# A change to a kernel

A Trainium2 kernel in raw Bass. Each change is traced through the code before it is run; then its result is given, and at the end why.

## The inputs

From the reference program:

~~~python
kernel_name = 'mk_cond_seq_d4_seqx_r8_4a6dd3'
~~~

The reference program's inputs, by name, type and shape:

~~~text
x: float32 [32, 32, 144]
cond_1152: float32 [32, 144]
L0_cond_qkv_w: float32 [144, 432]
L0_cond_qkv_b: float32 [432]
L0_cond_proj_w: float32 [144, 144]
L0_cond_proj_b: float32 [144]
L0_cond_fc1_w: float32 [144, 576]
L0_cond_fc1_b: float32 [576]
L0_cond_fc2_w: float32 [576, 144]
L0_cond_fc2_b: float32 [144]
L0_cond_ada_w: float32 [144, 864]
L0_cond_ada_b: float32 [864]
L1_cond_w_qkv: float32 [144, 432]
L1_cond_b_qkv: float32 [432]
L1_cond_w_proj: float32 [144, 144]
L1_cond_b_proj: float32 [144]
L1_cond_qn_g: float32 [9]
L1_cond_qn_b: float32 [9]
L1_cond_kn_g: float32 [9]
L1_cond_kn_b: float32 [9]
L1_cond_w1: float32 [144, 576]
L1_cond_b1: float32 [576]
L1_cond_w2: float32 [576, 144]
L1_cond_b2: float32 [144]
L1_cond_w_ada: float32 [144, 864]
L1_cond_b_ada: float32 [864]
L2_cond_P: float32 [144, 64]
L2_cond_W: float32 [2016, 144]
L2_cond_b: float32 [2016]
L3_cond_W_qkv: float32 [144, 432]
L3_cond_b_qkv: float32 [432]
L3_cond_W_proj: float32 [144, 144]
L3_cond_b_proj: float32 [144]
L3_cond_W_fc1: float32 [144, 576]
L3_cond_b_fc1: float32 [576]
L3_cond_W_fc2: float32 [576, 144]
L3_cond_b_fc2: float32 [144]
L3_cond_W_ada: float32 [144, 864]
L3_cond_b_ada: float32 [864]
~~~

## The kernel

This version passes the check below. Parts that the changes do not touch are left out, as marked.

~~~python
from contextlib import ExitStack
from math import factorial
import numpy as np
import concourse.bass as bass
from concourse import mybir
F32 = mybir.dt.float32
ALU = mybir.AluOpType
ACT = mybir.ActivationFunctionType
AX = mybir.AxisListType
P = 128
SEQ, TOK, D = 32, 32, 144
T = SEQ * TOK // P
B = P // TOK
C = D // 2
HEADS, DH = 16, 9
HC = HEADS // 2
QKV = 3 * D
VW = DH + 1
G4 = 4
MLP = 4 * D
MC = 5
HT = T // 2
HTOK = HT * P
R = 64
PAIRS = SEQ // 2
SQUARINGS = 5
# ... lines 27 to 34 stand in the diff
    with ExitStack() as ctx:
        def sb(name, shape):
            return ctx.enter_context(nc.sbuf_tensor(name, shape, F32))
        def sem(name):
            return ctx.enter_context(nc.semaphore(name))
        ps = ctx.enter_context(nc.psum_tensor("ps", [P, 8, 512], F32))
# ... lines 41 to 60 left out
        rstd = sb("rstd", [P, T])
        veps = sb("veps", [P, T])
# ... lines 63 to 71 stand in the diff
        kscale = sb("kscale", [C, HC])
# ... lines 73 to 78 stand in the diff
        W = sb("W", [R, R])
        M = sb("M", [R, R])
# ... lines 81 to 84 left out
        dg = sb("dg", [R, 4])
# ... lines 86 to 89 left out
        U = sb("U", [C, 2, 2, R])
        sgn = sb("sgn", [P, R])
        EG = sb("EG", [P, 2, PAIRS, R])
        A, A2 = EG[:, 0], EG[:, 1]
        A3 = sb("A3", [P, PAIRS, R])
        EF = sb("EF", [P, 2, PAIRS, R])
        pol = EF[:, 1]
# ... lines 97 to 111 left out
        o_dram = nc.dram_tensor("o_scratch", (SEQ, HEADS, TOK, DH), F32, kind="Internal").ap()
        v_dram = nc.dram_tensor("v_scratch", (R, SEQ, R), F32, kind="Internal").ap()
# ... lines 114 to 120 stand in the diff
        gseq_ps, gseq_sb, gate_ps, gate_sb = sem("gseq_ps"), sem("gseq_sb"), sem("gate_ps"), sem("gate_sb")
        v_ps, v_sb = sem("v_ps"), sem("v_sb")
        dve = sem("dve")
        act_own = sem("act_own")
        pool_own = sem("pool_own")
        gram_ps, w_ready, bc_ps, m_ready = sem("gram_ps"), sem("w_ready"), sem("bc_ps"), sem("m_ready")
        lit_in, lit_ps, lit_sb, ut_ps, ut_ready, u_ps, u_sb = (
            sem(s) for s in ("lit_in", "lit_ps", "lit_sb", "ut_ps", "ut_ready", "u_ps", "u_sb"))
        diag_ready, isd_ready = sem("diag_ready"), sem("isd_ready")
        a_ready, ex_ps, ex_act, ex_dve = sem("a_ready"), sem("ex_ps"), sem("ex_act"), sem("ex_dve")
        stats_ready, rstd_ready, xn_ready = sem("stats_ready"), sem("rstd_ready"), sem("xn_ready")
        xnT_ps, mod_done = sem("xnT_ps"), sem("mod_done")
        qkv_ps, qkv_sb = sem("qkv_ps"), sem("qkv_sb")
        qk_xc, qk_sq, qk_ss, qk_rstd, qk_norm = (sem(s) for s in ("qk_xc", "qk_sq", "qk_ss", "qk_rstd", "qk_norm"))
        v_spread = sem("v_spread")
        qkT_ps, q_sb, k_sb, k_act, k_dve = sem("qkT_ps"), sem("q_sb"), sem("k_sb"), sem("k_act"), sem("k_dve")
        s_ps, max_done, sub_done, exp_done = sem("s_ps"), sem("max_done"), sem("sub_done"), sem("exp_done")
        pT_ps, pT_sb, o_ps, o_sb = sem("pT_ps"), sem("pT_sb"), sem("o_ps"), sem("o_sb")
        oT_ps, oT_sb, pr_ps, gated1, x_mid = sem("oT_ps"), sem("oT_sb"), sem("pr_ps"), sem("gated1"), sem("x_mid")
        qk_prod, heads_out, o_stored = sem("qk_prod"), sem("heads_out"), sem("o_stored")
        o_back = [sem("o_back0"), sem("o_back1")]
        h_ps, gelu_done, m_ps, gated2, x_end = sem("h_ps"), sem("gelu_done"), sem("m_ps"), sem("gated2"), sem("x_end")
        xT_ps, xT_sb, z_ps, z_sb, y_ps, y_sb, d_ps, x_rot = (
            sem(s) for s in ("xT_ps", "xT_sb", "z_ps", "z_sb", "y_ps", "y_sb", "d_ps", "x_rot"))
# ... lines 145 to 151 stand in the diff
        EX0, EX1 = (3, 4), (5, 6)
        K_ACT = 3
# ... lines 154 to 157 left out
        def _(sp):
            sp.dma_start(cT[:], cond_t).then_inc(ld_cond, 16)
            sp.dma_start(ident[:], eye).then_inc(ld_id, 16)
            sp.dma_start(neg_below[:], below).then_inc(ld_id, 16)
            sp.dma_start(adaw[:, 0], ada_w[0]).then_inc(ld_ada[0], 16)
# ... lines 163 to 179 left out
            for p in range(2):
                sp.dma_start(EG[R * p:R * p + R, 1], v_dram[:, p:SEQ:2, :]).then_inc(ld_v, 16)
            for t in range(T):
                sp.wait_ge(heads_out, t + 1)
                for b in range(B):
                    sp.dma_start(o_dram[B * t + b].rearrange("h t d -> t h d"),
                                 o_heads[TOK * b:TOK * b + TOK, t % 2].rearrange("p (h d) -> p h d", h=HEADS)
                                 ).then_inc(o_stored, 16)
                sp.wait_ge(o_stored, 16 * B * (t + 1))
                if t >= 2:
                    sp.wait_ge(oT_ps, t - 1)
# ... lines 191 to 198 stand in the diff
                sp.dma_start(out.rearrange("(t p) f -> p t f", p=P)[:, HT * h:HT * h + HT],
                             x[:, HT * h:HT * h + HT]).then_inc(stored, 16)
# ... lines 201 to 210 stand in the diff
                mm = pe.matmul(ps[0:R, 7, 0:R], Pm[:, kc, :], Pm[:, kc, :], start=kc == 0, stop=kc == 1)
            mm.then_inc(gram_ps, 1)
            def bcast_row(src, k):
                pe.matmul(ps[0:R, 7, 0:R], ident[0:R, k:k + 1].to_broadcast([R, R]), src[:, :],
# ... lines 215 to 234 left out
            def chain(steps):
                first, chain_at[0] = chain_at[0], min(chain_at[0] + steps, CHAIN)
                for j in range(first, chain_at[0]):
                    chain_step(j)
            def modulation(n):
# ... lines 240 to 242 left out
                w = adaw[:, n % 2]
                for i, kind in enumerate((0, 1, 3, 4)):
# ... lines 245 to 257 stand in the diff
                if i >= 3:
                    pe.wait_ge(gate_sb, i - 2)
# ... lines 260 to 262 left out
            def rotation_generators():
                pe.wait_ge(ld_rot, 16)
                for r in range(2):
                    for kc in range(2):
                        k = C + 1 - kc
                        for q in range(B):
                            col = (r * B + q) * 512
# ... lines 270 to 276 stand in the diff
                            m = (first ^ p) * 8 + i
# ... lines 278 to 286 stand in the diff
                return lambda row, m: buf[row, i, m, :]
            def expm(e):
                if e == 0:
                    pe.wait_ge(gate_sb, NB * T)
# ... lines 291 to 319 stand in the diff
                    pe.wait_ge(mod_done, 2 * i + h - 1)
                if i == 1:
                    pe.wait_ge(ex_act, 2 + SQUARINGS)
                    pe.wait_ge(sub_done, T)
                for t in range(HT * h, HT * h + HT):
                    for c in range(2):
                        mm = pe.transpose(ps[0:C, 2 * h + c, (t % HT) * P:(t % HT + 1) * P],
                                          xn[:, t, c * C:(c + 1) * C], ident[:, :])
                mm.then_inc(xnT_ps, 1)
            def rotate():
                pe.wait_ge(u_sb, 1)
                for h in range(2):
# ... lines 332 to 345 left out
                    for i in range(HT * B // 2):
                        for p in range(2):
                            b = HT * B * h + 2 * i + p
                            row = slice(R * p, R * p + R)
# ... lines 350 to 354 left out
                    for t in range(HT * h, HT * h + HT):
                        if t >= 2:
                            pe.wait_ge(x_rot, t - 1)
                        pe.matmul(ps[:, 6 + t % 2, 0:D], xn_y[0:R, (t % HT) * P:(t % HT + 1) * P], UT[:, :],
                                  start=True, stop=True).then_inc(d_ps, 1)
            for n in range(NB):
                s = n % 2
                if n == 0:
                    chain(CH_START)
                    pe.wait_ge(silu_done, 1)
# ... lines 365 to 374 stand in the diff
                    elif n >= 1:
                        pe.wait_ge(gelu_done, 2 * MC * n)
                        pe.wait_ge(gated2, T * n)
                        if n == 2:
                            pe.wait_ge(x_rot, T)
                    elif t == 1:
                        pe.wait_ge(gseq_sb, 1)
                    chunked(ps[:, 4 + t % 3, 0:QKV], lambda kc, k: xmT[0:k, kc, t * P:(t + 1) * P],
                            lambda kc, k: wq[0:k, s, kc, :]).then_inc(qkv_ps, 1)
# ... lines 384 to 396 left out
                def sum_products(t):
                    pe.wait_ge(qk_prod, t + 1)
                    if t < 2:
                        pe.wait_ge(v_sb, 2)
                    else:
                        pe.wait_ge(sub_done, t - 1)
                    for d in range(DH):
# ... lines 404 to 411 stand in the diff
                    if n == 1:
                        pe.wait_ge(qk_norm, p // 2 + 1)
# ... lines 414 to 442 left out
                def values(t):
# ... lines 444 to 455 left out
                def o_transpose(t):
                    if n == 0:
                        pe.wait_ge(o_back[t % 2], 16 * (t // 2 + 1))
                    else:
                        pe.wait_ge(o_sb, T * na + t + 1)
                    if n or t:
                        pe.wait_ge(gated1, T * n + t)
                    for c in range(2):
                        mm = pe.transpose(ps[0:C, O_BANK[n], c * P:(c + 1) * P], o[:, t % 2, c * C:(c + 1) * C], ident[:, :])
                    mm.then_inc(oT_ps, 1)
                def project(t):
                    pe.wait_ge(oT_sb, T * n + t + 1)
                    if t == 0:
# ... lines 469 to 487 stand in the diff
                        project(st - 4)
# ... lines 489 to 492 left out
                    chain(1)
                    if 0 <= st - 1 < T:
                        probs_transpose(st - 1)
                    if 0 <= st - 2 < T:
                        values(st - 2)
# ... lines 498 to 513 stand in the diff
                        pe.wait_ge(gated2, T * n + t - 1)
                    else:
                        pe.wait_ge(gated1, T * (n + 1))
                    for m in range(MC):
                        rows = P if m < MC - 1 else R + 1
                        mm = pe.matmul(ps[:, FC2_BANK[t % 2], 0:D], hT[0:rows, m, t * P:(t + 1) * P], w2[0:rows, s, m, :],
# ... lines 520 to 527 stand in the diff
                    fc2(t)
        @block.vector
        def _(v):
            own = [0]
            def link(ins):
                own[0] += 1
                ins.then_inc(dve, 1)
                v.wait_ge(dve, own[0])
# ... lines 536 to 541 stand in the diff
                src = ps[0:C, 6, 0:8 * SEQ].rearrange("p (k m) -> p k m", k=4)
                dst = mod[:, n].rearrange("p k c b -> p k (c b)")
                v.tensor_copy(dst[:, 0:4:2], src[:, 0:4:2])
                v.tensor_scalar(dst[:, 1:4:2], src[:, 1:4:2], 1.0, None, ALU.add).then_inc(ada_sb, 1)
# ... lines 546 to 592 left out
            def chain(steps):
                first, chain_at[0] = chain_at[0], min(chain_at[0] + steps, CHAIN)
                for j in range(first, chain_at[0]):
                    chain_step(j)
# ... lines 597 to 602 left out
            def add_eye(buf, c):
                for p in range(2):
                    ins = v.scalar_tensor_tensor(out=buf[R * p:R * p + R], in0=eye_p[p], scalar=c,
                                                 in1=buf[R * p:R * p + R], op0=ALU.mult, op1=ALU.add)
                return ins
            def expm(e):
                if e == 1:
                    v.wait_ge(ex_act, 1)
                    link(v.tensor_scalar(pol, A2, cf[8], None, ALU.mult))
                    link(v.scalar_tensor_tensor(out=pol, in0=A, scalar=cf[7], in1=pol, op0=ALU.mult, op1=ALU.add))
                    add_eye(pol, cf[6]).then_inc(ex_dve, 1)
                elif e == 2:
                    link(v.tensor_scalar(EF[:, 0], A2, cf[5], None, ALU.mult))
                    link(v.scalar_tensor_tensor(out=EF[:, 0], in0=A, scalar=cf[4], in1=EF[:, 0], op0=ALU.mult, op1=ALU.add))
                    link(add_eye(EF[:, 0], cf[3]))
                    v.wait_ge(ex_ps, 3)
                    v.scalar_tensor_tensor(out=halves(pol), in0=pair_banks(EX0), scalar=-1.0, in1=halves(EF[:, 0]),
                                           op0=ALU.mult, op1=ALU.add).then_inc(ex_dve, 1)
                elif e == 3:
                    v.wait_ge(ex_dve, 2)
                    link(v.scalar_tensor_tensor(out=EF[:, 0], in0=A2, scalar=cf[2], in1=A, op0=ALU.mult, op1=ALU.add))
                    link(add_eye(EF[:, 0], 1.0))
                    v.wait_ge(ex_ps, 4)
                    v.scalar_tensor_tensor(out=halves(EF[:, 0]), in0=pair_banks(EX1), scalar=-1.0, in1=halves(EF[:, 0]),
                                           op0=ALU.mult, op1=ALU.add).then_inc(ex_dve, 1)
                elif e == EXPM - 1:
                    v.wait_ge(ex_ps, 5 + 2 * SQUARINGS - 1)
                    link(v.tensor_copy(halves(A3[:]), pair_banks(EX0)))
                    add_eye(A3, -1.0).then_inc(ex_dve, 1)
            def ln_stats(i, h):
# ... lines 633 to 639 stand in the diff
                    v.wait_ge(x_mid, T * (i // 2) + HT * (h + 1))
                for t in range(HT * h, HT * h + HT):
                    ins = v.bn_stats(bn[:, t, :], x[:, t, :])
                link(ins)
                for t in range(HT * h, HT * h + HT):
                    ins = v.bn_aggr(mv[:, t, :], bn[:, t, :])
                ins.then_inc(stats_ready, 1)
            def ln_apply(i, h):
                v.wait_ge(rstd_ready, 2 * i + h + 1)
                if i >= 1:
                    v.wait_ge(xnT_ps, 2 * i + h - 1)
                for t in range(HT * h, HT * h + HT):
                    ins = v.tensor_scalar(xn[:, t, :], x[:, t, :], mv[:, t, 0:1], rstd[:, t:t + 1],
                                          ALU.subtract, ALU.mult)
                ins.then_inc(xn_ready, 1)
            def modulate(i, h):
                n, k = i // 2, 2 * (i % 2)
                if i == 0:
                    v.wait_ge(ada_sb, 1)
                v.wait_ge(xnT_ps, 2 * i + h + 1)
                b0 = HT * B * h
                dst = xmT[0:C, :, HTOK * h:HTOK * (h + 1)].rearrange("p c (b t) -> p c b t", t=TOK)
                scale = mod[:, n, k + 1, :, b0:b0 + HT * B].unsqueeze(3).to_broadcast([C, 2, HT * B, TOK])
                shift = mod[:, n, k, :, b0:b0 + HT * B].unsqueeze(3).to_broadcast([C, 2, HT * B, TOK])
                link(v.tensor_tensor(dst, ps[0:C, 2 * h:2 * h + 2, :].rearrange("p c (b t) -> p c b t", t=TOK),
                                     scale, ALU.mult))
                v.tensor_tensor(dst, dst, shift, ALU.add).then_inc(mod_done, 1)
            for n in range(NB):
                if n == 0:
                    v.wait_ge(gram_ps, 1)
                    v.tensor_copy(W[:], ps[0:R, 7, 0:R]).then_inc(w_ready, 1)
                    v.wait_ge(ld_id, 32)
                    chain(CH_START)
                    modulation(0)
                if n == 2:
# ... lines 675 to 686 stand in the diff
                    v.tensor_scalar(kscale[:], kmask[:], gb[:, 2:3], None, ALU.mult)
                    v.tensor_scalar(kbias[:], kmask[:], gb[:, 3:4], None, ALU.mult)
                    modulation(1)
                    modulation(2)
                    chain(CH_SPREAD)
                    v.wait_ge(ld_v, 32)
                    v.tensor_tensor(A, A2, sgn[:].unsqueeze(1).to_broadcast([P, PAIRS, R]), ALU.mult).then_inc(a_ready, 1)
                    v.wait_ge(a_ready, 1)
                if n == 1:
                    for h in range(2):
# ... lines 697 to 702 left out
                        link(v.tensor_reduce(by_head(qk_sum), qk, AX.X, ALU.add))
                        link(v.tensor_scalar(qk_mean[:], qk_sum[:], 1.0 / DH, None, ALU.mult))
                        v.tensor_tensor(qk, qk, over_head(qk_mean), ALU.subtract).then_inc(qk_xc, 1)
                        v.wait_ge(qk_sq, h + 1)
# ... lines 707 to 712 stand in the diff
                na = n - 1
                def spread_keys(p):
# ... lines 715 to 717 left out
                    for j in range(K_ACT, HC):
                        dst = kexp[0:C, p % 2, :, :, j, :]
                        src = kT[:].rearrange("p (c b t) -> p c b t", c=2, t=TOK)
                        if n == 1:
                            ins = v.tensor_scalar(dst, src, kscale[:, j:j + 1], kbias[:, j:j + 1], ALU.mult, ALU.add)
                        else:
                            ins = v.tensor_scalar(dst, src, kmask[:, j:j + 1], None, ALU.mult)
# ... lines 725 to 728 left out
                def shift_scores(t):
                    v.wait_ge(s_ps, T * n + t + 1)
                    s = by_head(ps[:, t % 2, :])
                    v.tensor_reduce(rowmax[:, t % 2, :], s, AX.X, ALU.max).then_inc(max_done, 1)
                    v.wait_ge(max_done, T * n + t + 1)
                    if na >= 0 and (na or t >= 2):
                        v.wait_ge(pT_ps, T * na + t - 1)
                    v.tensor_tensor(by_head(probs[:, t % 2, :]), s,
                                    rowmax[:, t % 2, :].unsqueeze(2).to_broadcast([P, HEADS, keys]),
                                    ALU.subtract).then_inc(sub_done, 1)
                def normalise(t):
# ... lines 740 to 744 left out
                    v.tensor_tensor(o[:, t % 2, :].rearrange("p (h d) -> p h d", h=HEADS), acc[:, :, 0:DH],
                                    rinv[:, t % 2, :].unsqueeze(2).to_broadcast([P, HEADS, DH]),
                                    ALU.mult).then_inc(o_sb, 1)
                def weigh_heads(t):
                    pr = by_head(probs[:, t % 2, :])
                    values = qkv[:, t, 2 * D:].rearrange("p (k d) -> p d k", k=HEADS)
                    v.wait_ge(exp_done, t + 1)
# ... lines 752 to 767 stand in the diff
                        v.wait_ge(gate_sb, T * NB)
                    if t >= 4:
                        v.wait_ge(x_mid, T * n + t - 3)
                    elif n:
                        v.wait_ge(x_end, T * n)
                    v.tensor_tensor(delta[:, t % 4, :], ps[:, O_BANK[n], 0:D], gates[:, n, t, 0, :],
                                    ALU.mult).then_inc(gated1, 1)
                def gate2(t):
# ... lines 776 to 778 left out
                    else:
# ... lines 780 to 798 stand in the diff
                    if 0 <= st - 4 < T:
                        gate1(st - 4)
                    if st < T:
                        shift_scores(st)
                    chain(1)
                    if st < T and st % 2 == 0 and st // 2 + 1 < T // 2:
                        spread_keys(st // 2 + 1)
# ... lines 806 to 833 stand in the diff
                if n == 2:
# ... lines 835 to 837 left out
            def pair_banks(banks):
# ... lines 839 to 841 left out
            def expm(e):
                if e == 0:
                    a.wait_ge(ex_ps, 1)
                    a.mul(halves(A2), pair_banks(EX0), -1.0).then_inc(ex_act, 1)
                elif e == 1:
                    a.wait_ge(ex_ps, 2)
                    a.copy(halves(A3[:]), pair_banks(EX1)).then_inc(ex_act, 1)
                elif e == 4:
                    a.wait_ge(ex_ps, 5)
                    a.copy(halves(EF[:, 1]), pair_banks(EX0)).then_inc(ex_act, 1)
                elif 5 <= e < EXPM - 1:
                    i = e - 5
                    dst = EG if i % 2 == 0 else EF
                    a.wait_ge(ex_ps, 5 + 2 * i + 1)
                    a.copy(halves(dst[:, 0]), pair_banks(EX0))
                    a.wait_ge(ex_ps, 5 + 2 * i + 2)
                    a.copy(halves(dst[:, 1]), pair_banks(EX1)).then_inc(ex_act, 1)
            for n in range(NB):
                if n == 2:
                    for h in range(2):
# ... lines 862 to 868 left out
                        ydst = xn_y[0:R].rearrange("p (i q t) -> p i q t", q=2, t=TOK)
# ... lines 870 to 875 stand in the diff
                        a.wait_ge(v_spread, 2)
                    a.copy(qkv[:, t, :], ps[:, 4 + t % 3, 0:QKV]).then_inc(qkv_sb, 1)
                    if n == 1 and t % HT == HT - 1:
                        h = t // HT
# ... lines 880 to 888 stand in the diff
                        a.wait_ge(v_ps, r + 1)
# ... lines 890 to 897 left out
                def spread(p, part):
                    if part == 0:
                        a.wait_ge(qkT_ps, 4 * na + p + 1)
                        dst = qT[:, :, 2 * p * P:2 * (p + 1) * P]
                        src = ps[0:C, 4, :].rearrange("p (c t) -> p c t", c=2)
# ... lines 903 to 913 left out
                    for j in (range(0, 1) if part == 0 else range(1, K_ACT)):
                        dst = kexp[0:C, p % 2, :, :, j, :]
                        src = kT[:].rearrange("p (c b t) -> p c b t", c=2, t=TOK)
                        if n == 1:
                            ins = a.activation(dst, src, ACT.Identity, bias=kbias[:, j:j + 1], scale=kscale[:, j:j + 1])
                        else:
                            ins = a.activation(dst, src, ACT.Copy, scale=kmask[:, j:j + 1])
# ... lines 921 to 931 left out
                def o_out(t):
                    a.wait_ge(oT_ps, T * n + t + 1)
                    if n or t >= 2:
                        a.wait_ge(pr_ps, T * n + t - 1)
                    a.copy(oT[0:C, t % 2], ps[0:C, O_BANK[n], 0:2 * P].rearrange("p (c t) -> p c t", c=2)).then_inc(oT_sb, 1)
# ... lines 937 to 949 stand in the diff
                    if 0 <= st - 1 < T:
# ... lines 951 to 955 left out
                for i in range(2 * MC):
                    h, m = divmod(i, MC)
                    a.wait_ge(h_ps, 2 * MC * n + i + 1)
# ... lines 959 to 964 left out
        def _(g):
            own = [0]
            def link(ins):
# ... lines 968 to 973 stand in the diff
                g.wait_ge(gated, T * n + t + 1)
                g.tensor_tensor(x[:, t, :], x[:, t, :], delta[:, t % 4, :], ALU.add).then_inc(done, 1)
            def ln_rstd(i, h):
                t = slice(HT * h, HT * h + HT)
                g.wait_ge(stats_ready, 2 * i + h + 1)
# ... lines 979 to 990 stand in the diff
                            g.wait_ge(s_ps, t - 1)
                        q_, k_ = (qkv[:, t, i * D:(i + 1) * D].rearrange("p (h d) -> p d h", h=HEADS) for i in range(2))
                        g.tensor_tensor(prod_slot[t % 2].rearrange("p (d h k) -> p d h k", d=DH, h=HEADS),
                                        q_.unsqueeze(3).to_broadcast([P, DH, HEADS, HEADS]),
                                        k_.unsqueeze(2).to_broadcast([P, DH, HEADS, HEADS]),
                                        ALU.mult).then_inc(qk_prod, 1)
                        if t >= 6:
                            add_delta(n, t - 6, gated1, x_mid)
                    g.wait_ge(st_v, 16 * 2 * B)
                    g.wait_ge(gate_ps, T * NB)
                    link(g.memset(vexp[:], 0.0))
# ... lines 1002 to 1017 stand in the diff
                    for b in range(B):
                        for q in range(G4):
                            src = qkv[TOK * b:TOK * b + TOK, HT * h:HT * h + HT, 2 * D:].rearrange(
                                "p t (g s d) -> p t g s d", g=4, s=G4)[:, :, :, q, :]
                            dst = vexp[TOK * q:TOK * q + TOK].rearrange(
# ... lines 1023 to 1034 stand in the diff
    o[0:C, 0], o[0:C, 1], o[C, 0] = w[0:C], w[C:D], b
    return o
# ... lines 1037 to 1061 left out
    scale = 2.0 ** -SQUARINGS
# ... lines 1063 to 1083 left out
~~~

## The check

Each version is built for the chip and then run in the instruction-level simulator with its race detector on. The run must end, and the outputs must be finite and agree with the reference within bounds. A version can fail by a data race, a semaphore race, a deadlock, NaN or inf, wrong values, a read of memory that it has not written, or a refusal by the build. The simulator fills memory that was never written with NaN and refuses most reads of bytes that still belong to an earlier tile.

## Change 1, to the kernel above

~~~diff
--- before.py
+++ after.py
@@ -27,8 +27,8 @@
 EPS, QK_EPS = 1e-6, 1e-5
 NB = 3
 CHAIN = 2 * R + 3
-CH_START, CH_QKV, CH_SPREAD, CH_SUM, CH_EXPM = 3, 2, 12, 3, 2
-ISD_TILE = 4
+CH_START, CH_QKV, CH_SPREAD, CH_SUM, CH_EXPM = 3, 2, 12, 4, 4
+ISD_TILE = (R - CH_START - CH_QKV * 4 - CH_SPREAD) // (CH_SUM + CH_EXPM) + 1
 EXPM = 5 + SQUARINGS
 def fused_blocks(nc, x_in, cond_t, ada_w, qkv_w, proj_w, fc1_w, fc2_w, qk_gb, rot_w, p_in, pt_in,
                  eye, head_mask, below, seq_mask, skew, out):
@@ -63,9 +63,9 @@
         qk_sum = sb("qk_sum", [P, 4 * 2 * HEADS])
         qk_mean = sb("qk_mean", [P, 4 * 2 * HEADS])
         qk_rs = sb("qk_rs", [P, 4 * 2 * HEADS])
-        wq = sb("wq", [C + 1, 2, 2, QKV])
-        wp = sb("wp", [C + 1, 2, 2, D])
-        w1 = sb("w1", [C + 1, 2, 2, MLP])
+        wq = sb("wq", [P, 2, 2, QKV])
+        wp = sb("wp", [P, 2, 2, D])
+        w1 = sb("w1", [P, 2, 2, MLP])
         w2 = sb("w2", [P, 2, MC, D])
         ident = sb("ident", [P, P])
         kmask = sb("kmask", [C, HC])
@@ -73,6 +73,7 @@
         kbias = sb("kbias", [C, HC])
         gb = sb("gb", [C, 4])
         half_neg = sb("half_neg", [P, 1])
+        qk_eps = sb("qk_eps", [P, 1])
         cT = sb("cT", [C, 2, SEQ])
         sT = sb("sT", [P, 2, SEQ])
         neg_below = sb("neg_below", [R, R])
@@ -114,7 +115,7 @@
         ld_const, ld_cond, ld_x, ld_p = sem("ld_const"), sem("ld_cond"), sem("ld_x"), sem("ld_p")
         ld_ada = [sem(f"ld_ada{n}") for n in range(NB)]
         ld_rot, ld_v, st_v = sem("ld_rot"), sem("ld_v"), sem("st_v")
-        ld_id = sem("ld_id")
+        ld_id, pads_set = sem("ld_id"), sem("pads_set")
         ld_wq = [sem(f"ld_wq{n}") for n in range(NB)]
         ld_w = [sem(f"ld_w{n}") for n in range(NB)]
         silu_done, ones_set, ada_ps, ada_sb = sem("silu_done"), sem("ones_set"), sem("ada_ps"), sem("ada_sb")
@@ -145,7 +146,6 @@
         stored = sem("stored")
         LNS = 2 * NB
         ATT = T + 4
-        ATT0 = T + 5
         FC2_BANK = (6, 3)
         SPREAD_BANK = (2, 3, 4)
         O_BANK = (2, 3, 3)
@@ -191,8 +191,8 @@
                 sp.dma_start(o[:, t % 2, :], o_dram.rearrange("n h t d -> (n h t d)").rearrange(
                     "(i p f) -> i p f", p=P, f=D)[t]).then_inc(o_back[t % 2], 16)
             sp.wait_ge(m_ps, T)
-            sp.dma_start(wq[:, 0], qkv_w[2]).then_inc(ld_wq[2], 16)
-            for w, src in ((wp, proj_w), (w1, fc1_w), (w2, fc2_w)):
+            sp.dma_start(wq[0:C + 1, 0], qkv_w[2]).then_inc(ld_wq[2], 16)
+            for w, src in ((wp[0:C + 1], proj_w), (w1[0:C + 1], fc1_w), (w2, fc2_w)):
                 sp.dma_start(w[:, 0], src[2]).then_inc(ld_w[2], 16)
             for h in range(2):
                 sp.wait_ge(x_end, T * (NB - 1) + HT * (h + 1))
@@ -201,10 +201,10 @@
             sp.wait_ge(stored, 32)
         @block.tensor
         def _(pe):
-            def chunked(dst, lhs, rhs, bias=True):
-                k = C + 1 if bias else C
-                pe.matmul(dst, lhs(0, k), rhs(0, k), start=True, stop=False)
-                return pe.matmul(dst, lhs(1, C), rhs(1, C), start=False, stop=True)
+            def chunked(dst, lhs, rhs, padded=True):
+                k0, k1 = (P, P) if padded else (C + 1, C)
+                pe.matmul(dst, lhs(0, k0), rhs(0, k0), start=True, stop=False)
+                return pe.matmul(dst, lhs(1, k1), rhs(1, k1), start=False, stop=True)
             pe.wait_ge(ld_id, 32)
             pe.wait_ge(ld_p, 32)
             for kc in range(2):
@@ -245,13 +245,14 @@
                     for c in range(2):
                         col = kind * D + c * C
                         mm = chunked(ps[0:C, 6, (2 * i + c) * SEQ:(2 * i + c + 1) * SEQ],
-                                     lambda kc, k: w[0:k, kc, col:col + C], lambda kc, k: sT[0:k, kc, :])
+                                     lambda kc, k: w[0:k, kc, col:col + C], lambda kc, k: sT[0:k, kc, :],
+                                     padded=False)
                 mm.then_inc(ada_ps, 1)
                 if n >= 1:
                     pe.wait_ge(gseq_sb, n)
                 for i, kind in enumerate((2, 5)):
                     mm = chunked(ps[0:SEQ, 5, i * D:(i + 1) * D], lambda kc, k: sT[0:k, kc, :],
-                                 lambda kc, k: w[0:k, kc, kind * D:(kind + 1) * D])
+                                 lambda kc, k: w[0:k, kc, kind * D:(kind + 1) * D], padded=False)
                 mm.then_inc(gseq_ps, 1)
             def spread_gates(i):
                 pe.wait_ge(gseq_sb, i // T + 1)
@@ -270,7 +271,7 @@
                             mm = pe.matmul(ps[32 * q:32 * q + 32, r, :], sT[0:k, kc, :], rotw[0:k, kc, col:col + 512],
                                            start=kc == 0, stop=kc == 1)
                     mm.then_inc(v_ps, 1)
-            def pair_products(banks, lhs, rhs):
+            def pair_products(banks, lhs, rhs, every):
                 for first in range(2):
                     for i in range(8):
                         for p in range(2):
@@ -278,9 +279,10 @@
                             row = slice(R * p, R * p + R)
                             mm = pe.matmul(ps[row, banks[m // 8], (m % 8) * R:(m % 8 + 1) * R],
                                            lhs(row, m), rhs(row, m), start=True, stop=True)
-                    if first == 0:
-                        chain(1)
+                        if (first * 8 + i + 1) % every == 0 and (first, i) != (1, 7):
+                            chain(1)
                 mm.then_inc(ex_ps, 1)
+                chain(1)
             def mat(buf):
                 return lambda row, m: buf[row, m, :]
             def half_of(buf, i):
@@ -291,29 +293,28 @@
                     pe.wait_ge(gseq_sb, NB)
                     pe.wait_ge(ada_sb, NB)
                     pe.wait_ge(a_ready, 1)
-                    pair_products(EX0, mat(A), mat(A))
+                    pair_products(EX0, mat(A), mat(A), 4)
                 elif e == 1:
                     pe.wait_ge(ex_act, 1)
-                    pair_products(EX1, mat(A2), mat(A))
+                    pair_products(EX1, mat(A2), mat(A), 4)
                 elif e == 2:
                     pe.wait_ge(ex_act, 2)
                     pe.wait_ge(ex_dve, 1)
-                    pair_products(EX0, mat(A3), mat(pol))
+                    pair_products(EX0, mat(A3), mat(pol), 4)
                 elif e == 3:
                     pe.wait_ge(ex_dve, 2)
-                    pair_products(EX1, mat(A3), mat(pol))
+                    pair_products(EX1, mat(A3), mat(pol), 4)
                 elif e == 4:
                     pe.wait_ge(ex_dve, 3)
-                    pair_products(EX0, half_of(EF, 0), lambda row, m: ident[row, row])
+                    pair_products(EX0, half_of(EF, 0), lambda row, m: ident[row, row], 4)
                 else:
                     i = e - 5
                     src = EF if i % 2 == 0 else EG
                     pe.wait_ge(ex_act, 3 + i)
-                    pair_products(EX0, half_of(src, 1), half_of(src, 0))
+                    every = 8 if i < SQUARINGS - 1 else 4
+                    pair_products(EX0, half_of(src, 1), half_of(src, 0), every)
                     if i < SQUARINGS - 1:
-                        pair_products(EX1, half_of(src, 0), half_of(src, 1))
-                if e < 5 or e == EXPM - 1:
-                    chain(CH_EXPM - 1)
+                        pair_products(EX1, half_of(src, 0), half_of(src, 1), every)
             def ln_transpose(i, h):
                 pe.wait_ge(xn_ready, 2 * i + h + 1)
                 if i >= 1:
@@ -365,10 +366,11 @@
                     modulation(0)
                 if n == 2:
                     rotate()
-                for h in range(2):
-                    ln_transpose(2 * n, h)
+                ln_transpose(2 * n, 0)
                 pe.wait_ge(ld_wq[n], 16)
                 for t in range(T):
+                    if t == 2:
+                        ln_transpose(2 * n, 1)
                     pe.wait_ge(mod_done, 4 * n + t // HT + 1)
                     if t >= 3:
                         pe.wait_ge(qkv_sb, T * n + t - 2)
@@ -404,8 +406,8 @@
                         mm = pe.matmul(ps[:, t % 2, 0:HEADS * HEADS], ident[:, :],
                                        prod_slot[t % 2][:, d * HEADS * HEADS:(d + 1) * HEADS * HEADS],
                                        start=d == 0, stop=d == DH - 1)
-                        if d % 3 == 1:
-                            chain(CH_SUM // 3)
+                        if d % 2 == 1:
+                            chain(CH_SUM // 4)
                     mm.then_inc(s_ps, 1)
                 def qk_transpose(p):
                     pe.wait_ge(qkv_sb, T * n + (T if p == 0 else 2 * p + 2))
@@ -469,19 +471,22 @@
                         pe.wait_ge(ld_w[n], 16 * 3)
                     chunked(ps[:, O_BANK[n], 0:D], lambda kc, k: oT[0:k, t % 2, kc, :],
                             lambda kc, k: wp[0:k, s, kc, :]).then_inc(pr_ps, 1)
-                if n == 0:
-                    for st in range(ATT0):
-                        if 0 <= st - 5 < T:
-                            project(st - 5)
-                        if st < T:
-                            sum_products(st)
-                        else:
-                            chain(CH_SUM)
-                        if st < EXPM:
-                            expm(st)
-                        if 0 <= st - 4 < T:
-                            o_transpose(st - 4)
-                else:
+                for st in range(0 if n else ATT):
+                    if 0 <= st - 4 < T:
+                        project(st - 4)
+                    if st < T:
+                        sum_products(st)
+                    elif st < EXPM:
+                        chain(CH_SUM)
+                    if st < EXPM:
+                        expm(st)
+                    else:
+                        chain(2)
+                    if 0 <= st - 3 < T:
+                        o_transpose(st - 3)
+                    if st == ATT - 2:
+                        ln_transpose(2 * n + 1, 0)
+                if n:
                     qk_transpose(0)
                 for st in range(ATT if n else 0):
                     if 0 <= st - 4 < T:
@@ -498,16 +503,21 @@
                     if 0 <= st - 3 < T:
                         o_transpose(st - 3)
                     chain(1)
+                    if st == ATT - 2:
+                        ln_transpose(2 * n + 1, 0)
                 def fc1(h):
                     pe.wait_ge(mod_done, 4 * n + 2 + h + 1)
                     for m in range(MC):
                         i = MC * h + m
+                        if i == 3:
+                            ln_transpose(2 * n + 1, 1)
                         if i >= 2:
                             pe.wait_ge(gelu_done, 2 * MC * n + i - 1)
                         rows = min(P, MLP - P * m)
                         chunked(ps[0:rows, 4 + i % 2, :], lambda kc, k: w1[0:k, s, kc, m * P:m * P + rows],
                                 lambda kc, k: xmT[0:k, kc, HTOK * h:HTOK * (h + 1)]).then_inc(h_ps, 1)
-                        chain(1)
+                        if i < 2 or i >= MC:
+                            chain(1)
                 def fc2(t):
                     pe.wait_ge(gelu_done, 2 * MC * n + MC * (t // HT + 1))
                     if t >= 2:
@@ -520,8 +530,6 @@
                                        start=m == 0, stop=m == MC - 1)
                     mm.then_inc(m_ps, 1)
                     chain(1)
-                ln_transpose(2 * n + 1, 0)
-                ln_transpose(2 * n + 1, 1)
                 fc1(0)
                 fc1(1)
                 for t in range(T):
@@ -536,6 +544,7 @@
             link(v.memset(sT[64:P, :, :], 1.0))
             v.memset(xmT[64:P, :, :], 1.0)
             v.memset(oT[64:P, :, :, :], 1.0)
+            v.memset(qk_eps[:], QK_EPS)
             v.memset(half_neg[:], -0.5).then_inc(ones_set, 1)
             def modulation(n):
                 v.wait_ge(ada_ps, n + 1)
@@ -633,7 +642,7 @@
                 if i == 0:
                     v.wait_ge(ld_x, 16)
                 elif i == 4:
-                    v.wait_ge(x_rot, HT * (h + 1))
+                    v.wait_ge(x_rot, T)
                 elif i % 2 == 0:
                     v.wait_ge(x_end, x_updates(i // 2) - HT * (1 - h))
                 else:
@@ -675,12 +684,15 @@
                     for t in range(T):
                         v.wait_ge(d_ps, t + 1)
                         v.tensor_tensor(x[:, t, :], x[:, t, :], ps[:, 6 + t % 2, 0:D], ALU.add).then_inc(x_rot, 1)
-                for h in range(2):
-                    ln_stats(2 * n, h)
-                for h in range(2):
-                    ln_apply(2 * n, h)
-                for h in range(2):
-                    modulate(2 * n, h)
+                if n != 1:
+                    ln_stats(2 * n, 0)
+                    ln_apply(2 * n, 0)
+                    ln_stats(2 * n, 1)
+                    modulate(2 * n, 0)
+                else:
+                    ln_stats(2 * n, 1)
+                ln_apply(2 * n, 1)
+                modulate(2 * n, 1)
                 if n == 0:
                     chain(CH_QKV * HT)
                     v.wait_ge(ld_const, 16 * 4)
@@ -707,6 +719,7 @@
                         v.tensor_reduce(by_head(qk_sum), xn[:].rearrange("p a (g d) -> p (a g) d", d=DH).rearrange(
                             "p (t g) d -> p t g d", t=HT), AX.X, ALU.add).then_inc(qk_ss, 1)
                         v.wait_ge(qk_rstd, h + 1)
+                        link(v.reciprocal(qk_rs[:], qk_mean[:]))
                         v.tensor_tensor(qk, qk, over_head(qk_rs), ALU.mult).then_inc(qk_norm, 1)
                         if h == 0:
                             chain(HT)
@@ -752,16 +765,20 @@
                     link(v.tensor_reduce(rowmax[:, t % 2, :], pr, AX.X, ALU.add))
                     link(v.reciprocal(rinv[:, t % 2, :], rowmax[:, t % 2, :]))
                     prod = prod_pv.rearrange("p (h d k) -> p h d k", h=HEADS, d=DH)
-                    link(v.tensor_tensor(prod, pr.unsqueeze(2).to_broadcast([P, HEADS, DH, HEADS]),
-                                         values.unsqueeze(1).to_broadcast([P, HEADS, DH, HEADS]), ALU.mult))
-                    chain(1)
                     if t >= 2:
                         v.wait_ge(o_stored, 16 * B * (t - 1))
                     dst = o_heads[:, t % 2].rearrange("p (h d) -> p h d", h=HEADS)
-                    link(v.tensor_reduce(dst, prod, AX.X, ALU.add))
+                    for g in range(4):
+                        hs = slice(4 * g, 4 * g + 4)
+                        if g == 2 and t + 1 < T:
+                            shift_scores(t + 1)
+                        link(v.tensor_tensor(prod[:, hs], pr[:, hs].unsqueeze(2).to_broadcast([P, 4, DH, HEADS]),
+                                             values.unsqueeze(1).to_broadcast([P, 4, DH, HEADS]), ALU.mult))
+                        chain(1)
+                        link(v.tensor_reduce(dst[:, hs], prod[:, hs], AX.X, ALU.add))
+                        chain(1)
                     v.tensor_tensor(dst, dst, rinv[:, t % 2, :].unsqueeze(2).to_broadcast([P, HEADS, DH]),
                                     ALU.mult).then_inc(heads_out, 1)
-                    chain(1)
                 def gate1(t):
                     v.wait_ge(pr_ps, T * n + t + 1)
                     if n == 0 and t == 0:
@@ -780,19 +797,29 @@
                         v.wait_ge(x_mid, T * (n + 1))
                     v.tensor_tensor(delta[:, t % 4, :], ps[:, FC2_BANK[t % 2], 0:D], gates[:, n, t, 1, :],
                                     ALU.mult).then_inc(gated2, 1)
-                for st in range(0 if n else ATT0):
-                    if 0 <= st - 5 < T:
-                        gate1(st - 5)
-                    if 0 <= st - 1 < T:
+                def mlp_norm(st):
+                    if st == T:
+                        ln_stats(2 * n + 1, 0)
+                    if st == T + 1:
+                        ln_apply(2 * n + 1, 0)
+                    if st == ATT - 1:
+                        modulate(2 * n + 1, 0)
+                for st in range(0 if n else ATT):
+                    if 0 <= st - 4 < T:
+                        gate1(st - 4)
+                    if st == 0:
+                        chain(CH_SUM)
+                        shift_scores(0)
+                        chain(CH_EXPM)
+                    elif st <= T:
                         weigh_heads(st - 1)
-                        chain(CH_SUM - 2)
+                    elif st < EXPM:
+                        chain(CH_SUM + CH_EXPM)
                     else:
-                        chain(CH_SUM)
-                    if st < T:
-                        shift_scores(st)
+                        chain(2)
                     if st < EXPM:
-                        chain(CH_EXPM)
                         expm(st)
+                    mlp_norm(st)
                 if n:
                     spread_keys(0)
                 for st in range(ATT if n else 0):
@@ -806,28 +833,34 @@
                     if 0 <= st - 2 < T:
                         normalise(st - 2)
                     chain(1)
-                for h in range(2):
-                    ln_stats(2 * n + 1, h)
-                for h in range(2):
-                    ln_apply(2 * n + 1, h)
-                for h in range(2):
-                    modulate(2 * n + 1, h)
-                chain(2 * MC)
+                    mlp_norm(st)
+                ln_stats(2 * n + 1, 1)
+                chain(2)
+                ln_apply(2 * n + 1, 1)
+                modulate(2 * n + 1, 1)
+                chain(MC)
                 for t in range(T):
                     gate2(t)
                     chain(1)
+                    if n == 0 and t == HT:
+                        ln_stats(2, 0)
+                    if n == 0 and t == HT + 2:
+                        ln_apply(2, 0)
+                if n == 0:
+                    modulate(2, 0)
         @block.scalar
         def _(a):
             a.dma_start(Pm[:], p_in).then_inc(ld_p, 16)
             a.dma_start(PT[:], pt_in).then_inc(ld_p, 16)
-            a.dma_start(wq[:, 0], qkv_w[0]).then_inc(ld_wq[0], 16)
             a.wait_ge(ld_cond, 16)
             a.wait_ge(dve, 1)
             a.activation(sT[0:C], cT[:], ACT.Silu).then_inc(silu_done, 1)
-            for w, src in ((wp, proj_w), (w1, fc1_w), (w2, fc2_w)):
+            a.wait_ge(pads_set, 1)
+            a.dma_start(wq[0:C + 1, 0], qkv_w[0]).then_inc(ld_wq[0], 16)
+            for w, src in ((wp[0:C + 1], proj_w), (w1[0:C + 1], fc1_w), (w2, fc2_w)):
                 a.dma_start(w[:, 0], src[0]).then_inc(ld_w[0], 16)
-            a.dma_start(wq[:, 1], qkv_w[1]).then_inc(ld_wq[1], 16)
-            for w, src in ((wp, proj_w), (w1, fc1_w), (w2, fc2_w)):
+            a.dma_start(wq[0:C + 1, 1], qkv_w[1]).then_inc(ld_wq[1], 16)
+            for w, src in ((wp[0:C + 1], proj_w), (w1[0:C + 1], fc1_w), (w2, fc2_w)):
                 a.dma_start(w[:, 1], src[1]).then_inc(ld_w[1], 16)
             def gates_by_sequence(n):
                 a.wait_ge(gseq_ps, n + 1)
@@ -870,6 +903,9 @@
                         for p in range(2):
                             ins = a.copy(ydst[:, :, p, :], ps[0:R, 4 + p, 0:HTOK // 2].rearrange("p (i t) -> p i t", t=TOK))
                         ins.then_inc(y_sb, 1)
+                def deviation(h):
+                    a.wait_ge(qk_ss, h + 1)
+                    a.activation(qk_mean[:], qk_sum[:], ACT.Sqrt, bias=qk_eps[:, 0:1], scale=1.0 / DH).then_inc(qk_rstd, 1)
                 for t in range(T):
                     a.wait_ge(qkv_ps, T * n + t + 1)
                     if n == 2:
@@ -880,9 +916,11 @@
                         a.wait_ge(qk_xc, h + 1)
                         a.wait_ge(xnT_ps, 4 * n + 2)
                         if h == 1:
-                            a.wait_ge(qk_ss, 1)
+                            deviation(0)
                         a.activation(xn[:].rearrange("p a b -> p (a b)").rearrange("p (t g) -> p t g", t=HT),
                                      qkv[:, HT * h:HT * h + HT, 0:2 * D], ACT.Square).then_inc(qk_sq, 1)
+                if n == 1:
+                    deviation(1)
                 if n == 0:
                     gates_by_sequence(1)
                     for r in range(2):
@@ -937,13 +975,13 @@
                 if n:
                     spread(0, 0)
                     spread(0, 1)
-                for st in range(0 if n else ATT0):
+                for st in range(0 if n else ATT):
                     if st < T:
                         exponential(st)
                     if st < EXPM:
                         expm(st)
-                    if 0 <= st - 4 < T:
-                        o_out(st - 4)
+                    if 0 <= st - 3 < T:
+                        o_out(st - 3)
                 for st in range(ATT if n else 0):
                     if st // 2 + 1 < T // 2:
                         spread(st // 2 + 1, st % 2)
@@ -968,6 +1006,10 @@
                 own[0] += 1
                 ins.then_inc(pool_own, 1)
                 g.wait_ge(pool_own, own[0])
+            for w in (wq, wp, w1):
+                ins = g.memset(w[64:P], 0.0)
+            link(ins)
+            g.sem_inc(pads_set, 1)
             g.wait_ge(ones_set, 1)
             link(g.tensor_scalar(dg[:, 2:3], half_neg[0:R, 0:1], -1.0, None, ALU.mult))
             def add_delta(n, t, gated, done):
@@ -979,12 +1021,16 @@
                 link(g.tensor_scalar(veps[:, t], mv[:, t, 1], EPS, None, ALU.add))
                 g.tensor_tensor(rstd[:, t], veps[:, t], half_neg[:].to_broadcast([P, HT]), ALU.pow).then_inc(rstd_ready, 1)
             for n in range(NB):
-                for h in range(2):
-                    ln_rstd(2 * n, h)
+                if n != 1:
+                    ln_rstd(2 * n, 0)
+                ln_rstd(2 * n, 1)
                 if n == 0:
                     g.wait_ge(v_ps, 2)
                     for t in range(T):
                         g.wait_ge(qkv_sb, t + 1)
+                        if t == ISD_TILE:
+                            g.wait_ge(diag_ready, 1)
+                            g.tensor_tensor(dg[:, 1:2], dg[:, 0:1], dg[:, 2:3], ALU.pow).then_inc(isd_ready, 1)
                         if t == 1:
                             g.wait_ge(gseq_ps, NB)
                         if t >= 2:
@@ -1002,16 +1048,7 @@
                     for q in range(B):
                         link(g.memset(vexp[32 * q:32 * q + 32].rearrange("p s g (h d) -> p (s g) h d", h=G4)[:, :, q, DH:VW], 1.0))
                     link(g.memset(hT[R:P, MC - 1, :], 1.0))
-                    for t in range(2, T):
-                        if t == ISD_TILE:
-                            g.wait_ge(diag_ready, 1)
-                            g.tensor_tensor(dg[:, 1:2], dg[:, 0:1], dg[:, 2:3], ALU.pow).then_inc(isd_ready, 1)
-                        add_delta(n, t, gated1, x_mid)
                 for h in range(2 if n else 0):
-                    if n == 1:
-                        g.wait_ge(qk_ss, h + 1)
-                        link(g.tensor_scalar(qk_mean[:], qk_sum[:], 1.0 / DH, QK_EPS, ALU.mult, ALU.add))
-                        g.tensor_tensor(qk_rs[:], qk_mean[:], half_neg[:].to_broadcast([P, 4 * 2 * HEADS]), ALU.pow).then_inc(qk_rstd, 1)
                     g.wait_ge(qkv_sb, T * n + HT * (h + 1))
                     if n == 2:
                         g.wait_ge(o_ps, T)
@@ -1023,12 +1060,15 @@
                                 "p (t b) g (s d) -> p t b g s d", b=B, s=G4)[:, HT * h:HT * h + HT, b, :, q, 0:DH]
                             link(g.tensor_copy(dst, src))
                     g.sem_inc(v_spread, 1)
-                for t in range(T if n else 0):
+                for t in range(0 if n else 2, T):
                     add_delta(n, t, gated1, x_mid)
-                for h in range(2):
-                    ln_rstd(2 * n + 1, h)
+                    if t == HT:
+                        ln_rstd(2 * n + 1, 0)
+                ln_rstd(2 * n + 1, 1)
                 for t in range(T):
                     add_delta(n, t, gated2, x_end)
+                    if n == 0 and t == HT:
+                        ln_rstd(2, 0)
 def with_bias_row(w, b):
     n = w.shape[1]
     o = np.zeros((C + 1, 2, n), np.float32)
~~~

### Trace

1. The diff in order:
- Constants: CH_SUM 3→4, CH_EXPM 2→4, ISD_TILE 4→(64-3-8-12)//8+1 = 6.
- Buffers: `wq`, `wp`, `w1` go from 73 to 128 partitions. `qk_eps` and semaphore `pads_set` are new. ATT0 goes.
- SP and ACT weight loads target `[0:C + 1]`. The ACT loads wait on `pads_set`.
- PE: `chunked` contracts 128 rows unless `padded=False`. `pair_products` interleaves `chain`. Attention for n=0 uses ATT=12 trips. `ln_transpose` moves into the QKV loop, the attention loop and `fc1` (banks 0,1 for h=0, banks 2,3 for h=1).
- DVE: `qk_eps` memset, x_rot wait T, LN halves reordered, a `reciprocal` after `qk_rstd`, `weigh_heads` split in four with `shift_scores(t + 1)` inside, `mlp_norm`, and LN of i=2 h=0 moved into the tail of n=0.
- ACT: `deviation(h)` takes over the qk deviation. `o_out` moves to st-3.
- Pool: pad memsets, the isd step moved into the product loop, the qk power block removed, `ln_rstd` moved.

2. Padding. Is every new row of the 128-row contraction written? `g.memset(w[64:P], 0.0)` covers rows 64..127 of both slots, and the DMA then fills rows 0..72. `xmT` and `oT` hold 1.0 from row 64 up, with rows 0..71 rewritten later. Row 72 of chunk 1 is zero, since `o = np.zeros((C + 1, 2, n)` sets only `o[C, 0]`. Rows 73..127 give 1·0. The ada products keep 73 and 72 rows. Only the third memset carries the increment, but each Q7 core takes instructions in order and, by the Trainium skill's GPSIMD page, an instruction completes only when all eight cores have signalled, so the earlier two are finished too. The pads are sound.

3. Chain counts for n=0. Do PE and DVE stay in step? Both have done 3+8+12 = 23 before st=0, taking the unprinted PE calls at their constants. PE st=0: d=1,3,5,7 gives 4, and `pair_products` at every=4 gives 3 plus the final one, 4: total 31. DVE: 4, `shift_scores(0)`, 4: 31. Middle trip st=5: PE goes 63→67 in `sum_products(5)` before `s_ps` reaches 6, and DVE goes 63→67 in groups 0 and 1 before `shift_scores(5)`. Squarings e=5..8 make two products at two steps each, 4; e=9 makes one at four. st=8 and 9 give 8 on both sides, and st=10 and 11 give 2. The counts agree. Pool's wait on `diag_ready` at tile 6 precedes product 6, needed first at PE st=6, after 71 steps, so R=64 is passed. Where the PE places its QKV chain steps is left out, so whether they fit before `ln_transpose(0, 1)` at t=2 cannot be settled here.

4. LN moves. `ln_transpose(1, 0)` at st=10 writes banks 0,1 after `sub_done` T and `ex_act` 7 (increments: e=0, 1, 4, 5..8, seven). `ln_transpose(1, 1)` writes banks 2,3 after `xn_ready` 4, which follows every `gate1` and the linked copy out of bank 3. `ln_stats(2, 0)` makes `stats_ready` 5, the value Pool's `ln_rstd(2, 0)` waits for after add_delta 4; DVE gets there after `gate2(4)`, needing only earlier adds. `modulate(2, 0)` waits xnT_ps 5, issued by PE at the start of n=1 after all fc2. No cycle appears here.

5. The qk normalisation in n=1, where `qk_rstd` changes producer. Is each `qk_rstd` increment reachable before its wait? Pool's block that gave it is deleted, with its `g.wait_ge(qk_ss, h + 1)`. The only remaining producer printed is ACT's `deviation(h)`:
`a.wait_ge(qk_ss, h + 1)` then `a.activation(qk_mean[:], ...).then_inc(qk_rstd, 1)`.
Operands are legal: `qk_eps` is a [P, 1] bias written by DVE long before `qk_ss`, and ACT's write of `qk_mean` follows DVE's linked use.

6. Order on ACT in n=1. At t=3, h=0: `a.wait_ge(qk_xc, 1)`, `a.wait_ge(xnT_ps, 6)`, Square, qk_sq=1. No deviation is issued, since `if h == 1` is false. Tiles 4, 5, 6 and 7 are copied. At t=7, h=1: first `a.wait_ge(qk_xc, h + 1)`, that is 2; then the xnT wait; only then `deviation(0)`, which would raise `qk_rstd` to 1. `deviation(1)` stands after the t loop. The hunk numbering puts the qk_xc wait directly after `h = t // HT`, leaving no unprinted line between.

7. Order on DVE in the same `for h in range(2)`. h=0: the subtraction gives qk_xc=1; `v.wait_ge(qk_sq, 1)` is met by ACT's t=3; the reduce gives qk_ss=1; then `v.wait_ge(qk_rstd, h + 1)`, that is 1. The reciprocal, the scaling, `chain(HT)` and the whole h=1 trip come after it. The second `then_inc(qk_xc, 1)` is in that h=1 trip.

8. Could something break this circle? DVE waits for qk_rstd 1; ACT raises it after qk_xc 2; DVE raises qk_xc to 2 after qk_rstd 1. Each engine's sequencer runs its stream in order, so neither can skip its wait. In the old code Pool, a third engine, answered qk_ss 1 while ACT stood at qk_xc 2, so DVE could go on to h=1; the old `a.wait_ge(qk_ss, 1)` merely protected `xn`. With Pool's answer gone, no printed line raises `qk_rstd` from elsewhere. The cycle holds on every schedule.

9. Remaining places. For i=4 the x_rot wait of T makes the early `ln_apply(4, 0)` wait for every rotated tile. In `weigh_heads`, `shift_scores(t + 1)` uses the other slots of `probs` and `rowmax`, and `o_stored` still guards `o_heads`. These close.

10. Weighing. Padding, chain counts and bank reuse hold in the printed lines. The wait cycle DVE(qk_rstd 1) ↔ ACT(qk_xc 2) in n=1 is certain and stops the run before any output is stored. The forecast is a deadlock.

Verdict before the run: it deadlocks (chance of passing: 3 in 100).

### Result

The version deadlocked.

~~~text
DeadlockException: Deadlock detected!
simulate(): machine quiescent with 30 timeline(s) still parked — deadlock:
  core 0 I-1373: parked on SemWait { wait: SyncWait { sync_type: semaphore, id: 134, ant_name: Some("m_ready"), wait_mode: sem_ge_imm, wait_value: Some(58), wait_reg: None }, receive_overhead_ns: 29 }
  core 0 I-147: parked on SemWait { wait: SyncWait { sync_type: semaphore, id: 188, ant_name: Some("x_end"), wait_mode: sem_ge_imm, wait_value: Some(20), wait_reg: None }, receive_overhead_ns: 0 }
  core 0 I-4111: parked on SemWait { wait: SyncWait { sync_type: semaphore, id: 158, ant_name: Some("qk_rstd"), wait_mode: sem_ge_imm, wait_value: Some(1), wait_reg: None }, receive_overhead_ns: 7 }
[cut]
~~~

## Trying a fix

Steps 5 to 8 found this fault. I-4111, parked on `qk_rstd` 1, is step 7's wait. The first line's `m_ready` 58 likely awaits `chain(HT)` behind it; `x_end` 20 is SP's wait before the first of its two output stores. ACT's own wait is cut. `deviation(0)` must follow the first Square directly.

~~~diff
--- before.py
+++ after.py
@@ -916,10 +916,7 @@
                         a.wait_ge(qk_xc, h + 1)
                         a.wait_ge(xnT_ps, 4 * n + 2)
-                        if h == 1:
-                            deviation(0)
                         a.activation(xn[:].rearrange("p a b -> p (a b)").rearrange("p (t g) -> p t g", t=HT),
                                      qkv[:, HT * h:HT * h + HT, 0:2 * D], ACT.Square).then_inc(qk_sq, 1)
-                if n == 1:
-                    deviation(1)
+                        deviation(h)
                 if n == 0:
                     gates_by_sequence(1)
~~~

After each Square, DVE needs only `qk_sq` to give `qk_ss`, so `deviation(h)` needs neither `qk_xc` 2 nor later PE tiles, which may themselves await DVE's `chain(HT)`. Its wait on `qk_ss` 1 also keeps the second Square off `xn` until DVE has read it. `deviation(1)` keeps its place after tile 7. Blocks n=1 and n=2 have not run to their end, so a hidden order or race fault there is the main risk. Chance of passing: 77 in 100.

The patched version passed the check.

The pass confirms that the circle is gone and that n=1 and n=2 run to their end. The patch cures it; the patched version was not run on a chip. It gives up an overlap: ACT's copies of tiles 4 to 7 now wait for `qk_ss` 1. "`deviation(0)` must follow the first Square directly" is too strong: any place between that Square and the `qk_xc` 2 wait breaks the circle. Whether PE's chain allows a later one, like the `m_ready` reading, rests on left-out lines.

## Why change 1 failed

The deciding rule comes from the code: each engine meets its waits in program order, so a producer that is also a consumer has to give its result before it waits on what that result releases. Before the change Pool, a third engine, supplied `qk_rstd`, so ACT's early wait on `qk_xc` held nobody up. A chip would hang too (not run), since ACT and DVE queues are strict FIFO by the Trainium skill's page "PSUM — Partial Sum Buffer".

The trace in hindsight. The forecast of a deadlock was right, by the real cause. Steps 6 to 8 decided it, and the circle that they name stands in the printed lines. ACT's wait is cut from the message, and PE's chain calls are left out. So it is not shown whether ACT reached the `qk_xc` 2 wait, with tiles 4 to 7 copied as step 6 says, or stood at an earlier `qkv_ps` wait behind PE. Either way `deviation(0)` lay behind that wait.

Step 5 is false in "ACT's write of `qk_mean` follows DVE's linked use". The last such use is the subtraction, which is not linked; it carries `then_inc(qk_xc, 1)`, and ACT's earlier wait on `qk_xc` 1 orders the write. The conclusion stands.

The counts of 23, 31, 63, 67 and 71 chain steps, `ex_act` 7, `xnT_ps` 6 and ISD_TILE 6 recount correctly where the lines are printed.

Step 3 rested on left-out PE chain calls and left their placing open. The pass of the patched version, which leaves these hunks unchanged, settles that doubt for the check. The padding and the bank moves ran in the same pass; no run tested any of these hunks alone.

To carry over. When work moves from a third engine to one of two engines that already hand results to each other, check that the new producer issues it before any wait that can be met only after that result is used, whether the wait is on the consumer or on another engine behind it. Other waits on the consumer are harmless: `deviation(0)` itself waits on `qk_ss` 1. Here, `deviation(0)` had to come before the `qk_xc` 2 wait.
